# A change to a kernel

A Trainium2 kernel in raw Bass. Each change is traced through the code before it is run; then its result is given, and at the end why.

## The inputs

From the reference program:

~~~python
kernel_name = 'mk_xattn_ffn_d1_seqx_r8_073fe8'
~~~

The reference program's inputs, by name, type and shape:

~~~text
x: float32 [8, 128, 256]
ctx_512: float32 [8, 128, 64]
L0_xattn_Wq: float32 [256, 256]
L0_xattn_Wkv_expand: float32 [512, 64]
L0_xattn_Wout: float32 [256, 256]
L0_ffn_gate_weight: float32 [8, 256]
L0_ffn_gate_lora_A: float32 [16, 256]
L0_ffn_gate_lora_B: float32 [8, 16]
L0_ffn_gate_up_proj: float32 [8, 256, 256]
L0_ffn_down_proj: float32 [8, 128, 256]
L0_ffn_gup_lora_A: float32 [8, 16, 256]
L0_ffn_gup_lora_B: float32 [8, 256, 16]
L0_ffn_down_lora_A: float32 [8, 16, 128]
L0_ffn_down_lora_B: float32 [8, 256, 16]
~~~

## The kernel

This version passes the check below. Parts that the changes do not touch are left out, as marked.

~~~python
import concourse.bass as bass
from concourse import mybir
from contextlib import ExitStack
F32 = mybir.dt.float32
F32R = mybir.dt.float32r
BF16 = mybir.dt.bfloat16
ALU = mybir.AluOpType
ACT = mybir.ActivationFunctionType
AX = mybir.AxisListType
def cross_attention_moe_kernel(nc, x, ctx_kv, Wq, Wkv, Wout, gate_w, gate_A, gate_B,
                               gate_up, down, gup_A, gup_B, down_A, down_B, out):
    P = 128
    B, S, H = x.shape
    L = ctx_kv.shape[2]
    HD = 16
    NH = H // HD
    E = gate_w.shape[0]
    R = gate_A.shape[0]
    I = down.shape[1]
    HC = H // P
    NT = B
    GT = 4
    NG = NT // GT
    GN = GT * P
    NC = NH // 4
    VW = HD + 1
    SLOTS_Q = (0, 0, 0, 1, 1, 2)
    SLOTS_K = (0, 1, 2, 0, 1, 0)
    NS = len(SLOTS_Q)
    KS = NS * HD
    KM = KS + 3
    SCALE = 0.25
    LORA = 2.0
    EPS = 1e-5
    MASKED = -2.0 ** 127
    ONE_ONE = 1.00193786621093750
    ORDER = (2, 3, 0, 1)
    ROUTER_AT = GT + 1
    HEAD_AT = lambda i: i % HC * (NH // HC) + i // HC
    NM = (HC + 1) * E // 2
    EARLY = 6
    MERGE_BANK = lambda n: (3, 3, 4, 6, 3, 4)[n] if n < EARLY else (4, 6)[n % 2]
    MERGE_STEPS = (NM - EARLY) // 2
    ctx = ExitStack()
    with ctx:
        def sb(name, shape, dt=F32):
            return ctx.enter_context(nc.sbuf_tensor(name, shape, dt))
        def sem(name):
            return ctx.enter_context(nc.semaphore(name))
# ... lines 50 to 80 left out
        dn_hi = sb("dn_hi", [P, E, H], F32R)
        probsT = sb("probsT", [P, 2, NH, P])
        q_st = sb("q_st", [KM, 3, NH, P], BF16)
        k_st = sb("k_st", [KM, 3, NH, P], BF16)
        v_sb = sb("v_sb", [P, NT, NH, VW])
        xT_hi = sb("xT_hi", [P, HC, NT * P], F32R)
        xT_lo = sb("xT_lo", [P, HC, NT * P], F32R)
# ... lines 88 to 94 left out
        minus_half = sb("minus_half", [P, NT])
        m_sb = sb("m_sb", [P, 2, NH])
        m_rest = sb("m_rest", [P, NH])
        m_parts = sb("m_parts", [P, 3, NH], BF16)
        mT = sb("mT", [3 * NH, P], BF16)
        oT_sb = sb("oT_sb", [P, 4, P])
        r_den = sb("r_den", [P, NH])
        o_nat = sb("o_nat", [P, NH, HD])
        oT_hi = sb("oT_hi", [P, HC, P], F32R)
        oT_lo = sb("oT_lo", [P, HC, P], F32R)
# ... lines 105 to 110 left out
        earlier = sb("earlier", [P, E, E])
# ... lines 112 to 120 left out
        w_parts = sb("w_parts", [P, GT, 3, E], BF16)
        wT = sb("wT", [3 * E, NG, GN], BF16)
        pick = sb("pick", [3 * E, E, P], BF16)
        dnA_bd = raw[:, :].rearrange("p (e n) -> p e n", e=E)
        with nc.sbuf_tensor("upA_bd", [P, E, H], F32) as upA_bd:
# ... lines 126 to 128 left out
        with ExitStack() as early:
            def sbe(name, shape, dt=F32):
                return early.enter_context(nc.sbuf_tensor(name, shape, dt))
# ... lines 132 to 137 left out
        qk_dram = nc.dram_tensor("qk_parts", (2, NT, 3, HD, NH // HC, HC, P), BF16, kind="Internal").ap()
        bank = [ctx.enter_context(nc.psum_tensor(f"bank{i}", [P, 512], F32)) for i in range(8)]
        X2_BANK = lambda t: (bank[7][:, HC * P:2 * HC * P] if t < NT - 1 else bank[5][:, 0:HC * P])\
            .rearrange("p (a n) -> p a n", a=HC)
        QK_BANK = lambda j: bank[(5, 6, 7, 2)[j]]
        QK_PART = lambda j, t: parts[:, j // HC, t, :, j % HC, :]
        def merge_slice(w_up, w_dn, n):
            if n < HC * E // 2:
                c, e0 = divmod(2 * n, E)
                return w_up[:, c, e0:e0 + 2, :]
            e0 = 2 * n - HC * E
            return w_dn[:, e0:e0 + 2, :]
# ... lines 150 to 154 left out
        def S_(name):
            if name not in made:
                made[name] = sem(name)
            return made[name]
# ... lines 159 to 166 left out
        def _(sp):
            for g in range(NG):
                if g == 0:
                    sp.dma_start(x_sb[:, 0:GT, :], x_v[:, 0:GT, :]).then_inc(ld["x0"], 16)
                    sp.dma_start(wkv_raw, wkv_v).then_inc(ld["wkv"], 16)
                    sp.dma_start(ctx_sb[:, :, :], ctx_v).then_inc(ld["ctx"], 16)
                    sp.dma_start(wq_raw, Wq.rearrange("(c p) h -> p c h", p=P)).then_inc(ld["wq"], 16)
                else:
                    sp.dma_start(x_sb[:, GT:NT, :], x_v[:, GT:NT, :]).then_inc(ld["x1"], 16)
            sp.dma_start(upA_raw[:, :], gup_A.rearrange("e r h -> (e r) h")).then_inc(ld["upA"], 16)
# ... lines 177 to 188 left out
            def write_parts(g, which):
                sp.wait_ge(S_("k_part3" if which else "q_part3"), HC * (g + 1))
                for t in range(3):
                    dst = qk_dram[which, g * GT:(g + 1) * GT, t].rearrange("t d h c n -> (d h) t (c n)")
                    sp.dma_start(dst, parts[:, which, t, :, :, :].rearrange("p t c n -> p t (c n)"))\
                        .then_inc(S_("k_written" if which else "q_written"), 16)
            def load_stack(b):
                if b >= 3:
# ... lines 197 to 203 left out
                for part, (first, count) in enumerate(((0, 3), (3, 2), (5, 1))):
                    src = qk_dram[0, b, part].rearrange("d h c n -> d (h c n)")[None].to_broadcast([count, HD, NH * P])
                    dst = q_st[first * HD:(first + count) * HD, b % 3, :, :].rearrange("p h n -> p (h n)")
                    sp.dma_start(dst, src).then_inc(stack_loaded[b % 3], 16)
            def load_max(b):
                sp.wait_ge(S_("mT_copied"), b + 1)
                sp.dma_start(q_st[KS:KM, b % 3, :, :], mT[:, :]).then_inc(m_loaded[b % 2], 16)
            write_parts(0, 1)
            write_parts(0, 0)
# ... lines 213 to 217 left out
            for b in range(NT):
                if b + 1 < NT:
                    load_max(b + 1)
                if b + 3 < NT:
                    load_stack(b + 3)
            for g in range(NG):
                for k in range(2):
                    sp.wait_ge(S_("out_ready"), 2 * g + k + 1)
                    t0 = g * GT + 2 * k
                    sp.dma_start(out_v[:, t0:t0 + 2, :], x_sb[:, t0:t0 + 2, :]).then_inc(S_("stored"), 16)
            sp.wait_ge(S_("stored"), 16 * 2 * NG)
        @block.gpsimd
        def _(pool):
            step = [0]
            def link(ins):
                step[0] += 1
                ins.then_inc(S_("pool_chain"), 1)
                pool.wait_ge(S_("pool_chain"), step[0])
# ... lines 236 to 240 left out
            def k_third_parts(g):
                for i in range(HC):
                    pool.wait_ge(S_("part2"), 4 * g + i + 1)
                    pool.tensor_tensor(QK_PART(ORDER[i], 2), rest[:, i, :].rearrange("p (t n) -> p t n", t=GT),
                                       QK_PART(ORDER[i], 1), ALU.subtract).then_inc(S_("k_part3"), 1)
            def normaliser(which, lo, hi, name, n):
                pool.wait_ge(S_(name), n)
                link(pool.tensor_scalar(var_eps[:, lo:hi], mv[:, which, lo:hi, 1], EPS, None, ALU.add))
                pool.tensor_tensor(rstd[:, which, lo:hi], var_eps[:, lo:hi], minus_half[:, lo:hi], ALU.pow)\
                    .then_inc(S_("rstd1_ready" if which == 0 else "rstd2_ready"), 1)
            pool.wait_ge(S_("ident_made"), 1)
            pool.memset(k_st[KS:KM, :, :, :].bitcast(F32), ONE_ONE).then_inc(S_("k_ones"), 1)
# ... lines 253 to 282 left out
            def merge_low(n):
                if n == 0:
                    pool.wait_ge(S_("k_written"), 16 * 3 * NG)
                    pool.wait_ge(S_("q_written"), 16 * 3 * NG)
                    pool.wait_ge(S_("k_part3"), 2 * NG)
                    pool.wait_ge(S_("q_part3"), 2 * NG)
                    pool.wait_ge(S_("v_proj"), 2 * NG)
                    pool.wait_ge(S_("q_proj"), 2 * NG)
                pool.wait_ge(S_("highs_ready"), n + 1)
                pool.tensor_tensor(merge_slice(up_lo, dn_lo, n), merge_slice(up_w, dn_w, n),
                                   merge_slice(up_hi, dn_hi, n).bitcast(F32), ALU.subtract).then_inc(S_("lows_ready"), 1)
# ... lines 294 to 306 left out
        def _(act):
            def high(out_, in_, done, scale=1.0):
                act.activation(out_, in_, ACT.Copy, scale=scale).then_inc(S_(done), 1)
            def first_part(g, i):
                j = ORDER[i]
                act.wait_ge(S_("q_proj" if j < HC else "k_proj"), HC * g + j % HC + 1)
                if g:
                    act.wait_ge(S_("q_written" if j < HC else "k_written"), 16 * 3 * g)
                high(QK_PART(j, 0), QK_BANK(j)[:, :].rearrange("p (t n) -> p t n", t=GT), "part1")
            def second_part(g, i):
                act.wait_ge(S_("rest_ready"), 4 * g + i + 1)
                high(QK_PART(ORDER[i], 1), rest[:, i, :].rearrange("p (t n) -> p t n", t=GT), "part2")
            act.wait_ge(S_("wkv_T"), 1)
# ... lines 320 to 323 left out
            for ic in range(HC):
                high(wqT_hi[:, ic, :].rearrange("p (a d h) -> p a h d", a=HC, d=HD),
                     bank[2][:, ic * H:(ic + 1) * H].rearrange("p (a h d) -> p a h d", a=HC, d=HD), "wq_hi_ready", SCALE)
            for g in range(NG):
                act.wait_ge(S_("c_T"), g + 1)
                if g:
# ... lines 330 to 332 left out
                for ic in range(HC):
                    act.wait_ge(S_("x_T"), HC * g + ic + 1)
                    high(xT_hi[:, ic, xT_src(g)], bank[ic][:, :], "xT_hi_ready")
                first_part(g, 0)
                first_part(g, 1)
                for k in range(2):
                    act.wait_ge(S_("v_proj"), 2 * g + k + 1)
                    t0 = g * GT + 2 * k
                    high(v_sb[:, t0:t0 + 2, :, 0:HD],
                         bank[3 + k][:, :].rearrange("p (t h d) -> p t h d", t=2, d=HD), "v_ready")
                second_part(g, 0)
                second_part(g, 1)
                if g == 1:
                    act.wait_ge(S_("wo_T"), 1)
                    high(woT_hi[:, :, :].rearrange("p a n -> p (a n)"), bank[0][:, :], "wo_hi_ready")
                    act.wait_ge(S_("wr_T"), 1)
                    act.wait_ge(S_("wr_zero"), 2)
                    high(wr_hi[:, :, 0:E], bank[1][:, 0:HC * E].rearrange("p (a e) -> p a e", a=HC), "wr_hi_ready")
                first_part(g, 2)
                first_part(g, 3)
                second_part(g, 2)
                second_part(g, 3)
                if g == 0:
                    act.wait_ge(S_("gb_T"), 1)
                    high(gbT[:, :], bank[3][0:R, 0:E], "gbT_ready", LORA)
            def merge_high(n):
                act.wait_ge(S_("merged"), n + 1)
                high(merge_slice(up_hi, dn_hi, n), merge_slice(up_w, dn_w, n), "highs_ready")
            def copy_logits(g, bk):
                act.wait_ge(S_("lgT_ready"), g + 1)
                high(lgT[:, :], bk[0:E, :], "lgT_copied")
            def exp_logits(g):
                act.wait_ge(S_("lsub_ready"), g + 1)
                act.activation(lexp[:, :, :], lsub[:, :, :], ACT.Exp).then_inc(S_("lexp_ready"), 1)
            def copy_weights(g, bk):
                act.wait_ge(S_("wT_ready"), g + 1)
                act.activation(wT[:, g, :], bk[0:3 * E, 0:GN // 2].bitcast(BF16), ACT.Copy).then_inc(S_("wT_copied"), 1)
            def mT_copy(b):
                act.wait_ge(S_("mT_ready"), b + 1)
                if b:
                    act.wait_ge(m_loaded[(b - 1) % 2], 16 * ((b - 1) // 2 + 1))
                act.activation(mT[:, :], bank[5][0:3 * NH, 0:P // 2].bitcast(BF16), ACT.Copy).then_inc(S_("mT_copied"), 1)
            def exp_chunk(b, c):
                act.wait_ge(S_("sT_ready"), NC * b + c + 1)
                if b >= 2 and c == 0:
                    act.wait_ge(S_("pv_done"), b - 1)
                act.activation(probsT[:, b % 2, 4 * c:4 * c + 4, :].rearrange("p h n -> p (h n)"),
                               bank[2 + c % 2][:, :], ACT.Exp).then_inc(S_("exp_done"), 1)
            def silu_step(n):
                act.wait_ge(S_("gate_ready"), n + 1)
                if n >= 2:
                    act.wait_ge(S_("gated_ready"), n - 1)
                act.activation(silu[:, n % 2, :], bank[n % 2][:, :], ACT.Silu).then_inc(S_("silu_ready"), 1)
            def x2T_high(t):
                act.wait_ge(S_("x2_T"), t + 1)
                high(xT_hi[:, :, t * P:(t + 1) * P], X2_BANK(t), "x2T_hi")
            for n in range(EARLY // 2):
                merge_high(n)
            mT_copy(0)
            for b in range(NT + 1):
                if b < NT:
                    exp_chunk(b, 0)
                    exp_chunk(b, 1)
                if b == 0:
                    for n in range(EARLY // 2, EARLY):
                        merge_high(n)
                if b == NT:
                    copy_weights(0, bank[4])
                if b >= 2:
                    x2T_high(b - 2)
                if b == NT:
                    silu_step(1)
                if b < NT:
                    exp_chunk(b, 2)
                    exp_chunk(b, 3)
                if 1 <= b <= NT:
                    act.wait_ge(S_("o_T"), b)
                    if b >= 2:
                        act.wait_ge(S_("o_out"), b - 1)
                    high(oT_hi[:, :, :].rearrange("p a n -> p (a n)"), bank[6][:, 0:HC * P], "oT_hi_ready")
                if b < MERGE_STEPS:
                    merge_high(EARLY + 2 * b)
                if b < NT:
                    if b + 1 < NT:
                        mT_copy(b + 1)
                    act.wait_ge(S_("pv_done"), b + 1)
                    if b:
                        act.wait_ge(S_("on_ready"), b)
                    high(oT_sb[:, :, :].rearrange("p a n -> p (a n)"), bank[4][:, :], "oT_copied")
                if b < MERGE_STEPS:
                    merge_high(EARLY + 2 * b + 1)
                if b == NT - 1:
                    act.wait_ge(S_("lows_ready"), NM)
                    silu_step(0)
                if b == ROUTER_AT:
                    copy_logits(0, bank[6])
                if b == ROUTER_AT + 1:
                    exp_logits(0)
            for n in range(NG * E):
                k = n % 2
                act.wait_ge(S_("h_ready"), n + 1)
                if n >= 2:
                    act.wait_ge(S_("down_done"), n - 1)
                high(h_hi[:, k, :], h_f[:, k, :], "h_hi_ready")
                if n + 2 < NG * E:
                    silu_step(n + 2)
                if n == 0:
                    x2T_high(NT - 1)
                if n == 2:
                    copy_logits(1, bank[5])
                if n == 3:
                    exp_logits(1)
                if n == 5:
                    copy_weights(1, bank[5])
        @block.vector
        def _(dve):
            step = [0]
            def link(ins):
                step[0] += 1
                ins.then_inc(S_("dve_chain"), 1)
                dve.wait_ge(S_("dve_chain"), step[0])
            def low(out_, in_, hi, done, scale=1.0):
                dve.scalar_tensor_tensor(out=out_, in0=in_, scalar=scale, in1=hi.bitcast(F32), op0=ALU.mult,
                                         op1=ALU.subtract).then_inc(S_(done), 1)
            def norm_stats(which, t, done, src=None):
                link(dve.bn_stats(stats[:, which, t, :], x_sb[:, t, :]))
                dve.bn_aggr(mv[:, which, t, :], stats[:, which, t, :]).then_inc(S_(done), 1)
            def normalise(which, t, out_, done):
                dve.tensor_scalar(out_, x_sb[:, t, :], mv[:, which, t, 0:1], rstd[:, which, t:t + 1],
                                  ALU.subtract, ALU.mult).then_inc(S_(done), 1)
            def normalise_group(g):
                dve.wait_ge(S_("rstd1_ready"), g + 1)
                if g:
                    dve.wait_ge(S_("x_T"), HC * g)
                for t in range(GT):
                    normalise(0, g * GT + t, xhat[:, t, :], "xhat_ready")
# ... lines 469 to 471 left out
            def group_stats(g):
                dve.wait_ge(ld[f"x{g}"], 16)
                for t in range(g * GT, (g + 1) * GT):
                    norm_stats(0, t, "mv1_ready")
            def input_lows(g):
                dve.wait_ge(S_("cT_hi"), g + 1)
                low(cT[L:P, :], bank[4][L:P, :], cT[L:P, :], "cT_lo")
                for ic in range(HC):
                    dve.wait_ge(S_("xT_hi_ready"), HC * g + ic + 1)
                    low(xT_lo[:, ic, xT_src(g)], bank[ic][:, :], xT_hi[:, ic, xT_src(g)], "xT_lo_ready")
            def remainder(g, i):
                j = ORDER[i]
                dve.wait_ge(S_("part1"), 4 * g + i + 1)
                if g:
                    if i < HC:
                        dve.wait_ge(S_("k_part3"), HC * (g - 1) + i + 1)
                    else:
                        dve.wait_ge(S_("q_part3"), HC * (g - 1) + i - HC + 1)
                dve.tensor_tensor(rest[:, i, :].rearrange("p (t n) -> p t n", t=GT),
                                  QK_BANK(j)[:, :].rearrange("p (t n) -> p t n", t=GT), QK_PART(j, 0), ALU.subtract)\
                    .then_inc(S_("rest_ready"), 1)
            def q_third_part(g, i):
                dve.wait_ge(S_("part2"), 4 * g + i + 1)
                dve.tensor_tensor(QK_PART(ORDER[i], 2), rest[:, i, :].rearrange("p (t n) -> p t n", t=GT),
                                  QK_PART(ORDER[i], 1), ALU.subtract).then_inc(S_("q_part3"), 1)
            def merge(n):
                if n == 0:
                    dve.wait_ge(ld["up"], 32)
                if n == HC * E // 2:
                    dve.wait_ge(ld["dn"], 16)
                dve.wait_ge(S_("lora_product"), n + 1)
                w = merge_slice(up_w, dn_w, n)
                dve.tensor_tensor(w, bank[MERGE_BANK(n)][:, :].rearrange("p (e n) -> p e n", e=2), w, ALU.add)\
                    .then_inc(S_("merged"), 1)
            group_stats(0)
            dve.wait_ge(S_("wkv_hi_ready"), 2)
# ... lines 508 to 543 left out
            remainder(1, 3)
            for n in range(1, EARLY // 2):
                merge(n)
            def max_chunk(b, c):
                dve.wait_ge(S_("s_ready"), NC * b + c + 1)
                dve.reduce_max(m_sb[:, b % 2, 4 * c:4 * c + 4], bank[c % 2][:, :].rearrange("p (h n) -> p h n", h=4), AX.X)\
                    .then_inc(S_("max_done"), 1)
            def max_parts(b):
                m = m_sb[:, b % 2, :]
                dve.wait_ge(S_("max_done"), NC * (b + 1))
                if b:
                    dve.wait_ge(S_("mT_ready"), b)
                link(dve.tensor_scalar(m_parts[:, 0, :], m, -1.0, None, ALU.mult))
                link(dve.scalar_tensor_tensor(out=m_rest[:, :], in0=m, scalar=-1.0, in1=m_parts[:, 0, :],
                                              op0=ALU.mult, op1=ALU.subtract))
                link(dve.tensor_copy(m_parts[:, 1, :], m_rest[:, :]))
                dve.tensor_tensor(m_parts[:, 2, :], m_rest[:, :], m_parts[:, 1, :], ALU.subtract)\
                    .then_inc(S_("m_parts_ready"), 1)
            def route_logits(g):
                dve.wait_ge(S_("lg_ready"), g + 1)
                link(dve.tensor_copy(lg[:, :, :], bank[5][:, 0:GT * E].rearrange("p (t e) -> p t e", e=E)))
                link(dve.reduce_max(lmax[:, :], lg[:, :, :], AX.X))
                dve.tensor_tensor(lsub[:, :, :], lg[:, :, :], lmax[:, :, None].to_broadcast([P, GT, E]), ALU.subtract)\
                    .then_inc(S_("lsub_ready"), 1)
            def route_choose(g):
                other = lg[:, :, None, :].to_broadcast([P, GT, E, E])
                mine = lg[:, :, :, None].to_broadcast([P, GT, E, E])
                link(dve.tensor_tensor(above[:, :, :, :], other, mine, ALU.is_gt))
                link(dve.tensor_tensor(equal[:, :, :, :], other, mine, ALU.is_equal))
                link(dve.tensor_tensor(equal[:, :, :, :], equal[:, :, :, :],
                                       earlier[:, None, :, :].to_broadcast([P, GT, E, E]), ALU.mult))
                link(dve.tensor_tensor(above[:, :, :, :], above[:, :, :, :], equal[:, :, :, :], ALU.add))
                link(dve.reduce_sum(rank[:, :, :], above[:, :, :, :], AX.X))
                link(dve.tensor_scalar(chosen[:, :, :], rank[:, :, :], 1.5, None, ALU.is_lt))
            def route_weights(g):
                dve.wait_ge(S_("lexp_ready"), g + 1)
                link(dve.tensor_tensor(lpick[:, :, :], lexp[:, :, :], chosen[:, :, :], ALU.mult))
                link(dve.reduce_sum(lsum[:, :], lpick[:, :, :], AX.X))
                link(dve.reciprocal(linv[:, :], lsum[:, :]))
                link(dve.tensor_tensor(wts[:, :, :], lpick[:, :, :], linv[:, :, None].to_broadcast([P, GT, E]), ALU.mult))
                link(dve.tensor_copy(w_parts[:, :, 0, :], wts[:, :, :]))
                link(dve.tensor_tensor(w_rest[:, :, :], wts[:, :, :], w_parts[:, :, 0, :], ALU.subtract))
                link(dve.tensor_copy(w_parts[:, :, 1, :], w_rest[:, :, :]))
                dve.tensor_tensor(w_parts[:, :, 2, :], w_rest[:, :, :], w_parts[:, :, 1, :], ALU.subtract)\
                    .then_inc(S_("w_parts_ready"), 1)
            def add_residual(g):
                dve.wait_ge(S_("down_done"), (g + 1) * E)
                for k in range(2):
                    t0 = g * GT + 2 * k
                    dve.tensor_tensor(x_sb[:, t0:t0 + 2, :], bank[6 + k][:, :].rearrange("p (t n) -> p t n", t=2),
                                      x_sb[:, t0:t0 + 2, :], ALU.add).then_inc(S_("out_ready"), 1)
            def gate(n):
                k = n % 2
                if n == 0:
                    dve.wait_ge(S_("lows_ready"), NM)
                dve.wait_ge(S_("silu_ready"), n + 1)
                dve.wait_ge(S_("up_ready"), n + 1)
                dve.tensor_tensor(gated[:, k, :], bank[2 + k][:, :], silu[:, k, :], ALU.mult).then_inc(S_("gated_ready"), 1)
            def weigh(n):
                k = n % 2
                dve.wait_ge(S_("gated_ready"), n + 1)
                dve.wait_ge(S_("weight_ready"), n + 1)
                dve.tensor_tensor(h_f[:, k, :], bank[4][:, :], gated[:, k, :], ALU.mult).then_inc(S_("h_ready"), 1)
            for c in range(NC):
                max_chunk(0, c)
            max_parts(0)
            max_chunk(1, 0)
            max_chunk(1, 1)
            max_chunk(1, 2)
            q_third_part(1, 2)
            q_third_part(1, 3)
            for n in range(EARLY // 2, EARLY):
                merge(n)
            dve.wait_ge(S_("router_consts"), 1)
            def x2_normalise(t):
                dve.wait_ge(S_("rstd2_ready"), t + 1)
                if t:
                    dve.wait_ge(S_("x2_T"), t)
                normalise(1, t, x2hat[:, :], "x2hat_ready")
            def x2T_low(t):
                dve.wait_ge(S_("x2T_hi"), t + 1)
                low(xT_lo[:, :, t * P:(t + 1) * P], X2_BANK(t), xT_hi[:, :, t * P:(t + 1) * P], "x2T_lo")
            for b in range(NT + 1):
                if b + 1 < NT:
                    max_chunk(b + 1, 3)
                    max_parts(b + 1)
                if b >= 2:
                    x2_normalise(b - 2)
                if b == NT:
                    gate(0)
                if 1 <= b <= NT:
                    dve.wait_ge(S_("on_ready"), b)
                    on = bank[5][:, :].rearrange("p (h w) -> p h w", h=NH)
                    link(dve.reciprocal(r_den[:, :], on[:, :, HD]))
                    dve.tensor_tensor(o_nat[:, :, :], on[:, :, 0:HD], r_den[:, :, None].to_broadcast([P, NH, HD]), ALU.mult)\
                        .then_inc(S_("o_nat_ready"), 1)
                if b + 2 < NT:
                    max_chunk(b + 2, 0)
                if b < MERGE_STEPS:
                    merge(EARLY + 2 * b)
                if b >= 2:
                    x2T_low(b - 2)
                if 1 <= b <= NT:
                    dve.wait_ge(S_("oT_hi_ready"), b)
                    low(oT_lo[:, :, :].rearrange("p a n -> p (a n)"), bank[6][:, 0:HC * P],
                        oT_hi[:, :, :].rearrange("p a n -> p (a n)"), "oT_lo_ready")
                if b + 2 < NT:
                    max_chunk(b + 2, 1)
                if 1 <= b <= NT:
                    t = b - 1
                    if b == ROUTER_AT + 2:
                        route_choose(0)
                    if b == NT:
                        weigh(0)
                    dve.wait_ge(S_("o_out"), b)
                    link(dve.tensor_tensor(x_sb[:, t, :], bank[7][:, 0:H], x_sb[:, t, :], ALU.add))
                    norm_stats(1, t, "mv2_ready")
                if b < MERGE_STEPS:
                    merge(EARLY + 2 * b + 1)
                if b + 2 < NT:
                    max_chunk(b + 2, 2)
                if b == ROUTER_AT + 1:
                    route_logits(0)
                if b == ROUTER_AT + 2:
                    route_weights(0)
            for n in range(NG * E):
                g, e = divmod(n, E)
                k = n % 2
                if n:
                    weigh(n)
                if n + 1 < NG * E:
                    gate(n + 1)
                if n == 1:
                    x2T_low(NT - 1)
                if n == E:
                    add_residual(0)
                dve.wait_ge(S_("h_hi_ready"), n + 1)
                dve.tensor_tensor(h_lo[:, k, :], h_f[:, k, :], h_hi[:, k, :].bitcast(F32), ALU.subtract)\
                    .then_inc(S_("h_lo_ready"), 1)
                if n == 0:
                    x2_normalise(NT - 1)
                if n == 3:
                    route_logits(1)
                    route_choose(1)
                if n == 4:
                    route_weights(1)
            add_residual(1)
        @block.tensor
        def _(pe):
            def products(out_, pairs, done=None, start=True, stop=True, **kw):
                for i, (a, m) in enumerate(pairs):
                    last = pe.matmul(out_, a, m, start=start and i == 0, stop=stop and i == len(pairs) - 1, **kw)
                if done:
                    last.then_inc(S_(done), 1)
            def transpose_twice(out_, in_):
                pe.transpose(out_[0:L, :], in_, ident[:, :])
                return pe.matmul(out_[L:P, :], in_, ident[:, :], start=True, stop=True)
# ... lines 701 to 705 left out
            def context_T(g):
                if g == 0:
                    pe.wait_ge(ld["ctx"], 16)
                else:
                    pe.wait_ge(S_("v_ready"), 2 * g)
                for t in range(GT):
                    last = transpose_twice(bank[4][:, t * P:(t + 1) * P], ctx_sb[:, g * GT + t, :])
                last.then_inc(S_("c_T"), 1)
            def x_T(g):
                pe.wait_ge(S_("xhat_ready"), GT * (g + 1))
                if g:
                    pe.wait_ge(S_("xT_lo_ready"), HC * g)
                for ic in range(HC):
                    for t in range(GT):
                        last = pe.transpose(bank[ic][:, t * P:(t + 1) * P], xhat[:, t, ic * P:(ic + 1) * P], ident[:, :])
                    last.then_inc(S_("x_T"), 1)
            def kv_proj(g):
# ... lines 723 to 727 left out
                if g:
                    pe.wait_ge(S_("rest_ready"), 4 * g)
                    pe.wait_ge(S_("v_ready"), 2 * g)
                for oc in range(HC):
                    cols = slice(oc * P, (oc + 1) * P)
                    products(QK_BANK(HC + oc)[:, :], [(wkv_hi[:, cols], cT[:, :]), (wkv_lo[:, cols], cT[:, :])], "k_proj")
                if g:
                    pe.wait_ge(S_("merged"), 1)
                for k in range(2):
                    for t in range(2):
                        tok = slice((2 * k + t) * P, (2 * k + t + 1) * P)
                        products(bank[3 + k][:, t * H:(t + 1) * H],
                                 [(cT[:, tok], wkv_hi[:, H:2 * H]), (cT[:, tok], wkv_lo[:, H:2 * H])],
                                 "v_proj" if t else None)
            def q_proj(g):
                pe.wait_ge(S_("xT_lo_ready"), HC * (g + 1))
                for oc in range(HC):
                    cols = slice(oc * P, (oc + 1) * P)
                    products(QK_BANK(oc)[:, :],
                             [(w[:, ic, cols], xt[:, ic, xT_src(g)]) for ic in range(HC)
                              for w, xt in ((wqT_hi, xT_hi), (wqT_hi, xT_lo), (wqT_lo, xT_hi))], "q_proj")
            pe.wait_ge(ld["wq"], 16)
            for ic in range(HC):
                for oc in range(HC):
                    last = pe.transpose(bank[2][:, ic * H + oc * P:ic * H + (oc + 1) * P],
                                        wq_raw[:, oc, ic * P:(ic + 1) * P], ident[:, :])
            last.then_inc(S_("wq_T"), 1)
            context_T(0)
            x_T(0)
            kv_proj(0)
            q_proj(0)
            x_T(1)
            context_T(1)
            pe.wait_ge(ld["gate"], 48)
            pe.wait_ge(S_("v_ready"), 2)
            pe.transpose(bank[3][0:R, 0:E], gb_raw[:, :], ident[0:E, 0:E]).then_inc(S_("gb_T"), 1)
            pe.wait_ge(S_("gbT_ready"), 1)
            pe.wait_ge(ld["upB"], 32)
            pe.wait_ge(ld["dnB"], 32)
            for k, b_raw in enumerate((upB_raw, dnB_raw)):
                for c in range(HC):
                    last = pe.transpose(bank[3][:, k * H + c * P:k * H + (c + 1) * P],
                                        b_raw[:, c, :, :].rearrange("p e r -> p (e r)"), ident[:, :])
            last.then_inc(S_("lora_T"), 1)
            def lora_product(n):
                if n == 0:
                    pe.wait_ge(S_("lora_ready"), 1)
                    pe.wait_ge(S_("upA_spread"), 1)
                if n == 1:
                    pe.wait_ge(S_("v_ready"), 2 * NG)
                if n == 3:
                    pe.wait_ge(S_("rest_ready"), 4 * NG)
                if EARLY // 2 < n <= EARLY + 1:
                    pe.wait_ge(S_("merged"), (2, 3, 6, 4)[n - EARLY // 2 - 1])
                if n == HC * E // 2:
                    pe.wait_ge(S_("dnA_spread"), 1)
                for k in range(2):
                    out_ = bank[MERGE_BANK(n)][:, k * H:(k + 1) * H]
                    if n < HC * E // 2:
                        c, e0 = divmod(2 * n, E)
                        pair = (upA_bd[:, e0 + k, c * P:(c + 1) * P], loraBT[:, 0, :])
                    else:
                        pair = (dnA_bd[:, 2 * n - HC * E + k, :], loraBT[:, 1, :])
                    products(out_, [pair], "lora_product" if k else None)
            lora_product(0)
            kv_proj(1)
            pe.wait_ge(ld["wo"], 16)
            pe.wait_ge(S_("xT_lo_ready"), HC * NG)
            for ic in range(HC):
                for oc in range(HC):
                    last = pe.transpose(bank[0][:, ic * H + oc * P:ic * H + (oc + 1) * P],
                                        wo_raw[:, oc, ic * P:(ic + 1) * P], ident[:, :])
            last.then_inc(S_("wo_T"), 1)
            for ic in range(HC):
                products(bank[1][:, ic * E:(ic + 1) * E],
                         [(gw_raw[:, ic * P:(ic + 1) * P], ident[0:E, 0:E]), (ga_raw[:, ic * P:(ic + 1) * P], gbT[:, :])],
                         "wr_T" if ic else None)
            q_proj(1)
            for n in range(1, EARLY // 2):
                lora_product(n)
            def s_chunk(b, c):
                n = NC * b + c
                if c == 0:
                    pe.wait_ge(stack_loaded[b % 3], 16 * 6 * (b // 3 + 1))
                if b == 0 and c == 0:
                    pe.wait_ge(S_("wo_lo_ready"), 1)
                    pe.wait_ge(S_("wr_lo_ready"), 1)
                if n >= 2:
                    pe.wait_ge(S_("max_done"), n - 1)
                pe.matmul(bank[c % 2][:, :], ident_b[:, :], causal[:, :, :].rearrange("p h n -> p (h n)"),
                          start=True, stop=True, skip_group_check=True)
                for j in range(4):
                    h = 4 * c + j
                    last = pe.matmul(bank[c % 2][:, j * P:(j + 1) * P], q_st[0:KS, b % 3, h, :], k_st[0:KS, b % 3, h, :],
                                     start=False, stop=True, skip_group_check=True)
                last.then_inc(S_("s_ready"), 1)
            def sT_chunk(b, c):
                n = NC * b + c
                if c == 0:
                    pe.wait_ge(m_loaded[b % 2], 16 * (b // 2 + 1))
                if n == 1:
                    pe.wait_ge(S_("merged"), 5)
                if n >= 2:
                    pe.wait_ge(S_("exp_done"), n - 1)
                for j in range(4):
                    h = 4 * c + j
                    last = pe.matmul(bank[2 + c % 2][:, j * P:(j + 1) * P], k_st[0:KM, b % 3, h, :], q_st[0:KM, b % 3, h, :],
                                     start=True, stop=True)
                last.then_inc(S_("sT_ready"), 1)
            def max_T(b):
                if b == 0:
                    pe.wait_ge(S_("rest_ready"), 4 * NG)
                pe.wait_ge(S_("m_parts_ready"), b + 1)
                pe.transpose(bank[5][0:3 * NH, 0:P // 2].bitcast(BF16), m_parts[:, :, :].rearrange("p t h -> p (t h)"),
                             ident_b[:, :]).then_inc(S_("mT_ready"), 1)
            def lgT(g, bk):
                pe.wait_ge(S_("x2T_lo"), GT * (g + 1))
                products(bk[:, :], [(w[:, ic, :], xt[:, ic, xT_src(g)]) for ic in range(HC)
                                    for w, xt in ((wr_hi, xT_hi), (wr_hi, xT_lo), (wr_lo, xT_hi))], "lgT_ready")
            def lg_T(g):
                pe.wait_ge(S_("lgT_copied"), g + 1)
                for t in range(GT):
                    last = pe.transpose(bank[5][:, t * E:(t + 1) * E], lgT_rows[:, t * P:(t + 1) * P], ident[0:E, 0:E])
                last.then_inc(S_("lg_ready"), 1)
            def w_T(g, bk):
                pe.wait_ge(S_("w_parts_ready"), g + 1)
                for t in range(GT):
                    last = pe.transpose(bk[0:3 * E, t * P // 2:(t + 1) * P // 2].bitcast(BF16),
                                        w_parts[:, t, :, :].rearrange("p k e -> p (k e)"), ident_b[:, :])
                last.then_inc(S_("wT_ready"), 1)
            def gate_up_half(n, half, done):
                g, e = divmod(n, E)
                cols = slice(half * I, (half + 1) * I)
                products(bank[2 * half + n % 2][:, :],
                         [(w[:, ic, e, cols], xt[:, ic, xT_src(g)]) for ic in range(HC)
                          for w, xt in ((up_hi, xT_hi), (up_hi, xT_lo), (up_lo, xT_hi))], done)
            def gate_step(n):
                if n >= 2:
                    pe.wait_ge(S_("silu_ready"), n - 1)
                gate_up_half(n, 0, "gate_ready")
            def up_step(n):
                if n >= 2:
                    pe.wait_ge(S_("gated_ready"), n - 1)
                gate_up_half(n, 1, "up_ready")
            def weight_step(n):
                g, e = divmod(n, E)
                if e == 0:
                    pe.wait_ge(S_("wT_copied"), g + 1)
                if n:
                    pe.wait_ge(S_("h_ready"), n)
                products(bank[4][:, :], [(pick[:, e, :], wT[:, g, :])], "weight_ready")
            def down_step(n):
                g, e = divmod(n, E)
                k = n % 2
                pe.wait_ge(S_("h_lo_ready"), n + 1)
                if n == 0:
                    pe.wait_ge(S_("mv2_ready"), NT)
                    pe.wait_ge(S_("x2T_lo"), NT - 1)
                if e == 0 and g:
                    pe.wait_ge(S_("out_ready"), 2 * g)
                for t in range(GT):
                    tok = slice(t * P, (t + 1) * P)
                    for i, (a, w) in enumerate(((h_hi, dn_hi), (h_hi, dn_lo), (h_lo, dn_hi))):
                        last = pe.matmul(bank[6 + t // 2][:, (t % 2) * H:(t % 2 + 1) * H], a[:, k, tok], w[:, e, :],
                                         start=e == 0 and t % 2 == 0 and i == 0, stop=e == E - 1 and i == 2,
                                         skip_group_check=True)
                last.then_inc(S_("down_done"), 1)
            pe.wait_ge(S_("causal_made"), 1)
            pe.wait_ge(S_("k_ones"), 1)
            pe.wait_ge(S_("v_ones"), 1)
            for c in range(NC):
                s_chunk(0, c)
            s_chunk(1, 0)
            max_T(0)
            s_chunk(1, 1)
            s_chunk(1, 2)
            for n in range(EARLY // 2, EARLY):
                lora_product(n)
            def x2_T(t):
                pe.wait_ge(S_("x2hat_ready"), t + 1)
                for ic in range(HC):
                    last = pe.transpose(X2_BANK(t)[:, ic, :], x2hat[:, ic * P:(ic + 1) * P], ident[:, :])
                last.then_inc(S_("x2_T"), 1)
            for b in range(NT + 1):
                if b + 1 < NT:
                    s_chunk(b + 1, 3)
                if b == NT:
                    pe.wait_ge(S_("exp_done"), NC * NT)
                    up_step(0)
                    up_step(1)
                if b < NT:
                    sT_chunk(b, 0)
                if b < NT:
                    sT_chunk(b, 1)
                if 1 <= b <= NT:
                    pe.wait_ge(S_("oT_copied"), b)
                    if b < NT:
                        pe.wait_ge(S_("mT_copied"), b + 1)
                    if b == ROUTER_AT + 2:
                        pe.wait_ge(S_("lsub_ready"), 1)
                    for c in range(4):
                        last = pe.transpose(bank[5][:, c * P:(c + 1) * P], oT_sb[:, c, :], ident[:, :])
                    last.then_inc(S_("on_ready"), 1)
                if b + 2 < NT:
                    s_chunk(b + 2, 0)
                if b < MERGE_STEPS:
                    lora_product(EARLY + 2 * b)
                if b == NT:
                    w_T(0, bank[4])
                if b >= 2:
                    x2_T(b - 2)
                if b == NT:
                    weight_step(0)
                if b < NT:
                    sT_chunk(b, 2)
                    sT_chunk(b, 3)
                if 1 <= b <= NT:
                    pe.wait_ge(S_("o_nat_ready"), b)
                    if b == ROUTER_AT + 1:
                        pe.wait_ge(S_("lgT_copied"), 1)
                    if b <= MERGE_STEPS:
                        pe.wait_ge(S_("merged"), EARLY + 2 * b)
                    for ic in range(HC):
                        last = pe.transpose(bank[6][:, ic * P:(ic + 1) * P],
                                            o_nat[:, :, :].rearrange("p h d -> p (h d)")[:, ic * P:(ic + 1) * P], ident[:, :])
                    last.then_inc(S_("o_T"), 1)
                if b + 1 < NT:
                    max_T(b + 1)
                if b + 2 < NT:
                    s_chunk(b + 2, 1)
                if b == NT - 1:
                    pe.wait_ge(S_("lows_ready"), NM)
                    pe.wait_ge(S_("max_done"), NC * NT)
                    gate_step(0)
                if 1 <= b <= NT:
                    pe.wait_ge(S_("oT_lo_ready"), b)
                    if b >= 2:
                        pe.wait_ge(S_("x2T_lo"), b - 1)
                    products(bank[7][:, 0:H], [(a[:, ic, :], w[:, ic, :]) for ic in range(HC)
                                               for a, w in ((oT_hi, woT_hi), (oT_hi, woT_lo), (oT_lo, woT_hi))], "o_out")
                if b == NT - 1:
                    gate_step(1)
                if b == ROUTER_AT:
                    lgT(0, bank[6])
                if b < MERGE_STEPS:
                    lora_product(EARLY + 2 * b + 1)
                if b + 2 < NT:
                    s_chunk(b + 2, 2)
                if b < NT:
                    if b < MERGE_STEPS:
                        pe.wait_ge(S_("merged"), EARLY + 2 * b + 1)
                    for i in range(NH):
                        if i % 4 == 0:
                            pe.wait_ge(S_("probs_ready"), NC * b + i // 4 + 1)
                        if i == 0 and b:
                            pe.wait_ge(S_("oT_copied"), b)
                        h = HEAD_AT(i)
                        c, j = divmod(h, 4)
                        last = pe.matmul(bank[4][32 * j:32 * j + VW, c * P:(c + 1) * P], v_sb[:, b, h, :],
                                         probsT[:, b % 2, i, :], start=True, stop=True)
                    last.then_inc(S_("pv_done"), 1)
                if b == ROUTER_AT + 1:
                    pe.wait_ge(S_("mT_copied"), b + 2)
                    lg_T(0)
            for n in range(NG * E):
                if n + 2 < NG * E:
                    gate_step(n + 2)
                    up_step(n + 2)
                if n + 1 < NG * E and n != E - 1:
                    weight_step(n + 1)
                down_step(n)
                if n == E - 1:
                    weight_step(n + 1)
                if n == 0:
                    x2_T(NT - 1)
                if n == 1:
                    lgT(1, bank[5])
                if n == 2:
                    lg_T(1)
                if n == 4:
                    w_T(1, bank[5])
_INS = ["x", "ctx_512", "L0_xattn_Wq", "L0_xattn_Wkv_expand", "L0_xattn_Wout", "L0_ffn_gate_weight",
        "L0_ffn_gate_lora_A", "L0_ffn_gate_lora_B", "L0_ffn_gate_up_proj", "L0_ffn_down_proj",
        "L0_ffn_gup_lora_A", "L0_ffn_gup_lora_B", "L0_ffn_down_lora_A", "L0_ffn_down_lora_B"]
_OUT = ((8, 128, 256), "float32")
def kernel(**inputs):
    import numpy as _np
    import concourse.bacc as _bacc
    from concourse import mybir as _mybir
    from concourse.bass_utils import run_bass_kernel_spmd as _run
    nc = _bacc.Bacc("TRN2", target_bir_lowering=False, num_devices=1)
    arrays, args = {}, []
    for name in _INS:
        a = _np.ascontiguousarray(inputs[name])
        arrays[f"in_{name}"] = a
        args.append(nc.dram_tensor(f"in_{name}", a.shape, _mybir.dt.from_np(a.dtype), kind="ExternalInput").ap())
    args.append(nc.dram_tensor("out_0", _OUT[0], _mybir.dt.from_np(_np.dtype(_OUT[1])), kind="ExternalOutput").ap())
    cross_attention_moe_kernel(nc, *args)
    r = _run(nc, [arrays], core_ids=[0])
    return r.results[0]["out_0"]
~~~

## The check

Each version is built for the chip and then run in the instruction-level simulator with its race detector on. The run must end, and the outputs must be finite and agree with the reference within bounds. A version can fail by a data race, a semaphore race, a deadlock, NaN or inf, wrong values, a read of memory that it has not written, or a refusal by the build. The simulator fills memory that was never written with NaN and refuses most reads of bytes that still belong to an earlier tile.

## Change 1, to the kernel above

~~~diff
--- before.py
+++ after.py
@@ -371,7 +371,7 @@
                 act.wait_ge(S_("mT_ready"), b + 1)
                 if b:
                     act.wait_ge(m_loaded[(b - 1) % 2], 16 * ((b - 1) // 2 + 1))
-                act.activation(mT[:, :], bank[5][0:3 * NH, 0:P // 2].bitcast(BF16), ACT.Copy).then_inc(S_("mT_copied"), 1)
+                act.activation(mT[:, :], bank[6][0:3 * NH, HC * P:HC * P + P // 2].bitcast(BF16), ACT.Copy).then_inc(S_("mT_copied"), 1)
             def exp_chunk(b, c):
                 act.wait_ge(S_("sT_ready"), NC * b + c + 1)
                 if b >= 2 and c == 0:
@@ -396,6 +396,8 @@
                 if b == 0:
                     for n in range(EARLY // 2, EARLY):
                         merge_high(n)
+                if b + 1 < NT:
+                    mT_copy(b + 1)
                 if b == NT:
                     copy_weights(0, bank[4])
                 if b >= 2:
@@ -413,8 +415,6 @@
                 if b < MERGE_STEPS:
                     merge_high(EARLY + 2 * b)
                 if b < NT:
-                    if b + 1 < NT:
-                        mT_copy(b + 1)
                     act.wait_ge(S_("pv_done"), b + 1)
                     if b:
                         act.wait_ge(S_("on_ready"), b)
@@ -637,8 +637,6 @@
                     link(dve.reciprocal(r_den[:, :], on[:, :, HD]))
                     dve.tensor_tensor(o_nat[:, :, :], on[:, :, 0:HD], r_den[:, :, None].to_broadcast([P, NH, HD]), ALU.mult)\
                         .then_inc(S_("o_nat_ready"), 1)
-                if b + 2 < NT:
-                    max_chunk(b + 2, 0)
                 if b < MERGE_STEPS:
                     merge(EARLY + 2 * b)
                 if b >= 2:
@@ -647,6 +645,8 @@
                     dve.wait_ge(S_("oT_hi_ready"), b)
                     low(oT_lo[:, :, :].rearrange("p a n -> p (a n)"), bank[6][:, 0:HC * P],
                         oT_hi[:, :, :].rearrange("p a n -> p (a n)"), "oT_lo_ready")
+                if b + 2 < NT:
+                    max_chunk(b + 2, 0)
                 if b + 2 < NT:
                     max_chunk(b + 2, 1)
                 if 1 <= b <= NT:
@@ -837,8 +837,14 @@
             def max_T(b):
                 if b == 0:
                     pe.wait_ge(S_("rest_ready"), 4 * NG)
+                if b > 1:
+                    pe.wait_ge(S_("oT_lo_ready"), b - 1)
+                if 0 < b <= MERGE_STEPS:
+                    pe.wait_ge(S_("merged"), EARLY + 2 * (b - 1) if b > 1 else 4)
+                if b == ROUTER_AT + 2:
+                    pe.wait_ge(S_("lgT_copied"), 1)
                 pe.wait_ge(S_("m_parts_ready"), b + 1)
-                pe.transpose(bank[5][0:3 * NH, 0:P // 2].bitcast(BF16), m_parts[:, :, :].rearrange("p t h -> p (t h)"),
+                pe.transpose(bank[6][0:3 * NH, HC * P:HC * P + P // 2].bitcast(BF16), m_parts[:, :, :].rearrange("p t h -> p (t h)"),
                              ident_b[:, :]).then_inc(S_("mT_ready"), 1)
             def lgT(g, bk):
                 pe.wait_ge(S_("x2T_lo"), GT * (g + 1))
@@ -921,15 +927,13 @@
                     sT_chunk(b, 1)
                 if 1 <= b <= NT:
                     pe.wait_ge(S_("oT_copied"), b)
-                    if b < NT:
-                        pe.wait_ge(S_("mT_copied"), b + 1)
                     if b == ROUTER_AT + 2:
                         pe.wait_ge(S_("lsub_ready"), 1)
                     for c in range(4):
                         last = pe.transpose(bank[5][:, c * P:(c + 1) * P], oT_sb[:, c, :], ident[:, :])
                     last.then_inc(S_("on_ready"), 1)
-                if b + 2 < NT:
-                    s_chunk(b + 2, 0)
+                if b + 1 < NT:
+                    max_T(b + 1)
                 if b < MERGE_STEPS:
                     lora_product(EARLY + 2 * b)
                 if b == NT:
@@ -943,17 +947,13 @@
                     sT_chunk(b, 3)
                 if 1 <= b <= NT:
                     pe.wait_ge(S_("o_nat_ready"), b)
-                    if b == ROUTER_AT + 1:
-                        pe.wait_ge(S_("lgT_copied"), 1)
-                    if b <= MERGE_STEPS:
-                        pe.wait_ge(S_("merged"), EARLY + 2 * b)
+                    pe.wait_ge(S_("mT_copied"), min(b + 2, NT))
                     for ic in range(HC):
                         last = pe.transpose(bank[6][:, ic * P:(ic + 1) * P],
                                             o_nat[:, :, :].rearrange("p h d -> p (h d)")[:, ic * P:(ic + 1) * P], ident[:, :])
                     last.then_inc(S_("o_T"), 1)
-                if b + 1 < NT:
-                    max_T(b + 1)
                 if b + 2 < NT:
+                    s_chunk(b + 2, 0)
                     s_chunk(b + 2, 1)
                 if b == NT - 1:
                     pe.wait_ge(S_("lows_ready"), NM)
@@ -987,7 +987,6 @@
                                          probsT[:, b % 2, i, :], start=True, stop=True)
                     last.then_inc(S_("pv_done"), 1)
                 if b == ROUTER_AT + 1:
-                    pe.wait_ge(S_("mT_copied"), b + 2)
                     lg_T(0)
             for n in range(NG * E):
                 if n + 2 < NG * E:
~~~

### Trace

1. Hunks in order.
- ACT `mT_copy` now reads `bank[6][0:3 * NH, HC * P:HC * P + P // 2]` instead of bank 5.
- The ACT loop moves `mT_copy(b + 1)` up, ahead of `x2T_high` and of the `oT_hi` copy.
- DVE moves `max_chunk(b + 2, 0)` after the `oT_lo` subtraction.
- PE `max_T` writes bank 6 and gains waits on `oT_lo_ready`, `merged` and `lgT_copied`.
- The PE loop drops `mT_copied` before the bank 5 transposes, puts `max_T(b + 1)` after `on_ready`, and moves `s_chunk(b + 2, 0)` later.
- Before `o_T`, PE drops the `merged` and `lgT_copied` waits and gains `mT_copied, min(b + 2, NT)`.
- PE drops `mT_copied` before `lg_T(0)`.

2. Sizes. `out` is (8, 128, 256), so H=256, HC=2, NH=16, NC=4, NT=8 and ROUTER_AT=5. The transpose output is 48 partitions, fp32 columns 256:320 of bank 6, viewed as 128 bf16 columns. That is within the 512-column bank and even in length. ScalarE may read bf16 from PSUM at an element-aligned address, so the operand is legal.

3. Tenants of bank 6. They are `QK_BANK(1)` for q; `MERGE_BANK(3)=6` and odd merges from n=7; `o_T` in columns 0:256; `lgT(0, bank[6])` in all 512; the later down products in all 512; and now mT in 256:320. Each neighbour has to be ordered against the mT write and against its ACT read.

4. Before the loop, does `max_T(0)` meet the q projection? `if b == 0: pe.wait_ge(S_("rest_ready"), 4 * NG)` waits for 8, the last subtraction that reads bank 6. That DVE read is finished, and part1 precedes rest. This use closes.

5. What PE writes next in bank 6? The issue order is `max_T(0)`, `s_chunk(1, 1)`, `s_chunk(1, 2)`, then `lora_product(n)` for n = 3, 4, 5. Product 3 goes to bank 6: `out_ = bank[MERGE_BANK(n)][:, k * H:(k + 1) * H]`. Its k=1 half covers columns 256:512 on all 128 partitions, hence the bytes of mT(0). Has ACT copied them by then?

6. Waits of `lora_product(3)`: `if n == 3: pe.wait_ge(S_("rest_ready"), 4 * NG)`. The next test, `EARLY // 2 < n`, is 3 < 3, false. So it waits only for rest_ready 8, already met before `max_T(0)`. `mT_copied` does not appear.

7. Could an earlier wait on PE imply the copy? `s_chunk(1, 1)` has n=5 and waits for max_done 4; `s_chunk(1, 2)` has n=6 and waits for max_done 5. Both come from DVE `max_chunk`, which waits on `s_ready`, a PE count. DVE `max_parts(0)` has b=0 and skips its mT_ready wait. No ACT increment following `mT_copy(0)` enters this chain. The stack wait applies only at c == 0 and stands before `max_T(0)`.

8. The first printed PE wait downstream of the copy is in `sT_chunk(0, 0)`: `m_loaded[b % 2]`, fed by SP `load_max`, which waits for `mT_copied`. It is issued after the three lora products. So the ACT read of bank 6 in `mT_copy(0)` and the PE write of `lora_product(3)` are ordered by nothing. ACT also runs three `merge_high` steps first, the last on `merged` 3, so the copy can be late. The accesses share bytes and a bank × quadrant, which the Trainium skill's PSUM page calls a collision when simultaneous. In the earlier text mT was in bank 5, so this pair did not exist.

9. Does `merge(3)` also matter? DVE reads all of bank 6 after `lora_product`, while ACT may still be at `mT_copy(0)`. This is the same missing order, a bank conflict at most.

10. Loop, b=0: `max_T(1)` waits for `merged` 4, which is `merge(3)` on DVE, issued before its loop, so reachable. m_parts_ready 2 comes from DVE at b=0. ACT `mT_copy(1)` follows `merge_high` 3 to 5 and needs m_loaded[0] 16. Next in bank 6 is `lora_product(7)` at b=0 (where MERGE_STEPS > 0). It waits for `merged` 4 only, and `mT_copied` 2 is not waited at b=0 because that line is under `if 1 <= b <= NT`. PE does pass `probs` and sT waits: `sT_chunk(0, 2)` needs exp_done 1 and `sT_chunk(0, 3)` exp_done 2, both ACT counts issued ahead of `mT_copy(1)`. That may be a second unordered pair of the same kind.

11. b=1: `max_T(2)` is issued before the `o_T` transposes. Its argument is 2, so `pe.wait_ge(S_("oT_lo_ready"), b - 1)` demands 1. Who raises it? DVE at its b=1 runs `low(oT_lo...)` after `oT_hi_ready` 1; ACT raises that after `act.wait_ge(S_("o_T"), b)` with b=1; `o_T` becomes 1 only with the PE transposes of iteration 1, behind `max_T(2)` in PE's own stream. MATMULs keep program order on PE. The cycle PE → DVE → ACT → PE is closed: the run cannot get past this point.

12. Remaining places. At b=6, `max_T(7)` waits for `lgT_copied` 1, produced from b=5, so that line is reachable. The dropped `mT_copied` before `lg_T(0)` is harmless, since bank 5 no longer holds mT. Moving `s_chunk(b + 2, 0)` and `max_chunk(b + 2, 0)` later keeps chunk order on both engines. Partly omitted `kv_proj` and `load_stack` do not alter steps 6 and 11.

13. Weighing. Two faults stand: the unordered reuse of bank 6 by `lora_product(3)` against `mT_copy(0)`, and the hang at `max_T(2)`. Both exist on every schedule, the first as a missing order and the second as a cycle. The race lies before the loop, so both accesses have executed when PE reaches iteration 1. A race detector working on ordering should report it before the stop; if it does not, the run ends in the deadlock. The forecast is a data race on bank 6, with deadlock as the alternative.

Verdict before the run: it fails with a data race (chance of passing: 2 in 100).

### Result

The version failed with a data race.

~~~text
PsumBankConflict: PSUM bank conflict (core 0): PE WRITE(bank6) and the earlier Activation READ(bank6) both use PSUM bank 6, partitions 0-31, and nothing orders them: the earlier instruction is Activation instruction #37 and engine PE is only synchronized with Activation instructions through #31.
Prior Instruction I-452 : ACT Activation wait:S[mT_ready]>=1 out=[dt.bfloat16@mT_set:[[128, 48], [1, 128]]] in=[dt.bfloat16@bank6_set+512:[[1024, 48], [1, 128]], 0, 1, 0] func=ActivationFunctionType.Copy  update:S[mT_copied]++1
Current Instruction I-1523 :  PE Matmult wait:S[rest_ready]>=8 out=[dt.float32@bank6_set:[[512, 128], [1, 256]]] in=[dt.float32@loraBT_set:[[512, 128], [1, 256]], dt.float32@upA_bd_set+1536:[[2048, 128], [1, 128]]] start_tensor_calc=True stop_tensor_calc=True tile_size=(128, 128) tile_position=(0, 0) 
~~~

## Trying a fix

Step 8 found it: PE I-1523 is `lora_product(3)`, ACT I-452 (#37) is `mT_copy(0)`; PE knows ACT through #31. Product 3 needs `mT_copied` 1. Step 10's pair needs 2 before product 7. Step 11's cycle needs `oT_lo_ready` b - 2, the last `o_T` issued earlier.

~~~diff
--- before.py
+++ after.py
@@ -778,4 +778,7 @@
                 if n == 3:
                     pe.wait_ge(S_("rest_ready"), 4 * NG)
+                    pe.wait_ge(S_("mT_copied"), 1)
+                if n == EARLY + 1:
+                    pe.wait_ge(S_("mT_copied"), 2)
                 if EARLY // 2 < n <= EARLY + 1:
                     pe.wait_ge(S_("merged"), (2, 3, 6, 4)[n - EARLY // 2 - 1])
@@ -838,6 +841,6 @@
                 if b == 0:
                     pe.wait_ge(S_("rest_ready"), 4 * NG)
-                if b > 1:
-                    pe.wait_ge(S_("oT_lo_ready"), b - 1)
+                if b > 2:
+                    pe.wait_ge(S_("oT_lo_ready"), b - 2)
                 if 0 < b <= MERGE_STEPS:
                     pe.wait_ge(S_("merged"), EARLY + 2 * (b - 1) if b > 1 else 4)
~~~

Both copies can finish before their new waits: `max_T(0)` and `max_T(1)` are issued earlier, and `merge_high` needs only merges through 5. Later products follow the `mT_copied` wait before `o_T`. For `max_T(4)`, `m_parts_ready` 5 follows `merge(11)` in DVE order, so no `merged` 12 is needed. The corrected `oT_lo_ready` count is already met an iteration earlier. The remaining risk is a left-out wait in `load_stack` or an ordering hidden there; it weighs little. Chance of passing: 90 in 100.

The patched version passed the check.

The run confirms that the build and simulator accept both new waits and the corrected count; it tested no hunk alone, and the patched version was not run on a chip. The argument that both copies can finish also rests on left-out lines: `mT_copy(1)` waits for the load of `load_max(0)`, whose call is not printed. The patch cures the fault and gives up the overlap of products 3 and 7 with the copies. "Later products follow the `mT_copied` wait" is false of product 8, issued before it at b=1 but in bank 4; 9 and 11 follow it.

## Why change 1 failed

The rule that decides the case is the checker's: two engines that use one PSUM bank on the same partitions need an order, even on disjoint columns. Before the change mT lay in bank 5, so nothing that PE did in bank 6 could meet its copy.

The run that passed also removed a second fault. A wait placed ahead of an engine's own instruction must not ask for a count that is raised only after that instruction.

A run on a chip could go wrong: the Trainium skill's PSUM page measures a TensorE write at the same time as a ScalarE read in one bank and quadrant as `PSUM_COLLISION`, with mostly wrong data read.

The trace in hindsight. Steps 5 to 8 decided it, and they hold. The message first meets the pair at the k=0 half, while step 5 stressed the k=1 half that shares bytes.

Step 10's doubt about `lora_product(7)` is real in the code, but no run showed it alone; the patched version closes it. That step's mention of `probs` waits does not bear on the pair, since at b=0 PE meets them only after `lora_product(7)`. The cycle in step 11 also holds, though no run reached it. The patched version lacks it, since `max_T` asks for `oT_lo_ready` only when b > 2, and then for b - 2.

To carry over. When a PSUM result moves to another bank, list every access to that bank on the same 32-partition quadrants by an engine other than the new reader's, reads and writes alike, including code ahead of the loop, and check that each is ordered against the new read, by a direct wait or through a chain of waits. When a producer moves earlier in a loop, recheck that its waits name counts that can be reached without anything its own engine issues after the wait.
